# A change to a kernel

A Trainium2 kernel in raw Bass. Each change is traced through the code before it is run; then its result is given, and at the end why.

## The inputs

From the reference program:

~~~python
kernel_name = 'mk_gnn_resnorm_d2_gnn_r8_21c742'
_drawn_inputs = setup_inputs
def setup_inputs(seed: int=0):
    np.random.seed(seed)
    _w = jnp.asarray
    def _rec_inputs():
        import jax
        import jax.numpy as jnp
        _gk = jax.random.key(seed)
        x = -0.0003019 + 1 * jax.random.normal(jax.random.fold_in(_gk, 1), (2500, 1024), jnp.float32)
        src = jax.random.randint(jax.random.fold_in(_gk, 2), (80000,), 0, 2500, jnp.int32)
        dst = jnp.minimum((2500 * jax.random.uniform(jax.random.fold_in(_gk, 3), (80000,)) ** 2.0).astype(jnp.int32), 19999)
        _o = jnp.argsort(dst, stable=True)
        src = src[_o]
        dst = dst[_o]
        edge_weight = jax.random.uniform(jax.random.fold_in(_gk, 12), (80000,), jnp.float32, 0.0, 0.999998)
        return (x, src, dst, edge_weight)
    x, src, dst, edge_weight = _rec_inputs()
    def _L0_gnn_setup():
        import jax, jax.numpy as jnp
        import numpy as np
        N, IN_FEAT, OUT_FEAT, HEADS, E = (2500, 1024, 256, 4, 40000)
        NEG_SLOPE = 0.2
        key = jax.random.key(seed)
        k1, k2, k3, k4, k5, k6 = jax.random.split(key, 6)
        h = jax.random.normal(k1, (N, IN_FEAT), dtype=jnp.float32)
        src = jax.random.randint(k2, (E,), 0, N, dtype=jnp.int32)
        dst = jax.random.randint(k3, (E,), 0, N, dtype=jnp.int32)
        W = jax.random.normal(k4, (HEADS, IN_FEAT, OUT_FEAT), dtype=jnp.float32) * (1.0 / np.sqrt(IN_FEAT))
        a_l = jax.random.normal(k5, (HEADS, OUT_FEAT), dtype=jnp.float32) * (1.0 / np.sqrt(OUT_FEAT))
        a_r = jax.random.normal(k6, (HEADS, OUT_FEAT), dtype=jnp.float32) * (1.0 / np.sqrt(OUT_FEAT))
        return {'h': h, 'W': W, 'a_l': a_l, 'a_r': a_r, 'src': src, 'dst': dst}
    _L0_gnn_all = _L0_gnn_setup()
    _L0_gnn_in = {k: v for k, v in _L0_gnn_all.items() if k in ('W', 'a_l', 'a_r')}
    del _L0_gnn_all
    def _L1_gnn_setup():
        import jax, jax.numpy as jnp
        import numpy as np
        N_NODES = 2500
        N_EDGES = 40000
        F_IN = 1024
        F_OUT = 1024
        key = jax.random.key(seed)
        k1, k2, k3, k4, k5 = jax.random.split(key, 5)
        x = jax.random.normal(k1, (N_NODES, F_IN), dtype=jnp.float32)
        std = 1.0 / np.sqrt(F_OUT)
        W = jax.random.uniform(k2, (F_IN, F_OUT), minval=-std, maxval=std, dtype=jnp.float32)
        edge_w = jax.random.uniform(k3, (N_EDGES,), dtype=jnp.float32)
        src = jax.random.randint(k4, (N_EDGES,), 0, N_NODES, dtype=jnp.int32)
        dst = jax.random.randint(k5, (N_EDGES,), 0, N_NODES, dtype=jnp.int32)
        return {'x': x, 'W': W, 'edge_w': edge_w, 'src': src, 'dst': dst}
    _L1_gnn_all = _L1_gnn_setup()
    _L1_gnn_in = {k: v for k, v in _L1_gnn_all.items() if k in ('W',)}
    del _L1_gnn_all
    return {'x': x, 'src': src, 'dst': dst, 'edge_weight': edge_weight, 'L0_gnn_W': _L0_gnn_in['W'], 'L0_gnn_a_l': _L0_gnn_in['a_l'], 'L0_gnn_a_r': _L0_gnn_in['a_r'], 'L1_gnn_W': _L1_gnn_in['W']}
def setup_inputs(seed=0):
    import zlib
    import numpy as np
    out = dict(_drawn_inputs(seed))
    spreads = {}
    factors = {}
    for name, (base, spread) in spreads.items():
        noise = np.random.default_rng([zlib.crc32(name.encode()), seed]).standard_normal(out[name].shape)
        drawn = base * np.exp(spread * noise) if base else spread * noise
        out[name] = jnp.asarray(drawn.astype(out[name].dtype))
    for name, factor in factors.items():
        out[name] = (out[name] * factor).astype(out[name].dtype)
    return out
~~~

## The kernel

This version passes the check below. Parts that the changes do not touch are left out, as marked.

~~~python
import concourse.bass as bass
from concourse import mybir
from contextlib import ExitStack
def gat_gcn_resnorm(nc, x, src, dst, edge_weight, W0, a_l, a_r, W1, out):
    f32, f32r = mybir.dt.float32, mybir.dt.float32r
    bf16, f16, i32 = mybir.dt.bfloat16, mybir.dt.float16, mybir.dt.int32
    ALU, ACT, AX = mybir.AluOpType, mybir.ActivationFunctionType, mybir.AxisListType
    N, F = x.shape
    H, _, FH = W0.shape
    E = src.shape[0]
    T = 125
    NT = N // T
    KF = F // 128
    HALF = F // 2
    FA = FH + 1
    C = E // 128
    CB = C // T
    WD = 25
    WC = WD * NT
    WT = T // WD
    NW = N // WD
    SUBS = (13, 12)
    NS = len(SUBS)
    SUB0 = [sum(SUBS[:k]) for k in range(NS)]
    NB = 2 * NS * WT
    BATCH = 3
    PAIR = 2
    CPAD = C + 2 * PAIR - 1
    PARTS = 3
    R = PARTS * H
# ... lines 31 to 34 left out
    ROUNDS_MAX = NW * NS * C
    PER_TILE = WT * NS
# ... lines 37 to 45 left out
    x_t = x.rearrange("(t p) f -> t p f", p=T)
    out_t = out.rearrange("(t p) f -> t p f", p=T)
    def tile_of(dram, t):
        return dram[bass.ds(t, 1)].rearrange("o p f -> (o p) f")
    ctx = ExitStack()
    with ctx:
        def sem(name):
            return ctx.enter_context(nc.semaphore(name))
        SIZE = {f32: 4, f32r: 4, i32: 4, bf16: 2, f16: 2}
        BASE = (nc.sbuf_base + 31) // 32 * 32
        LIMIT = nc.sbuf_top - BASE
        class Region:
            def __init__(self, at):
                self.at = at
            def __call__(self, name, shape, dt=f32):
                n = SIZE[dt]
                for d in shape[1:]:
                    n *= d
                self.at = (self.at + 31) // 32 * 32
                t = nc.alloc_sbuf_tensor_at(name, shape, dt, offset=BASE + self.at)
                self.at += n
                assert self.at <= LIMIT, (name, self.at)
                return t
# ... lines 69 to 78 left out
        low = l0("low", [128, CPAD])
        weight = [l0(f"weight{j}", [128, CPAD]) for j in range(PARTS)]
        ranges = l0("ranges", [1, (NT + 1) * NB], i32)
        iota = l0("iota", [128, WC], f16)
        lane = l0("lane", [128, 1])
        rng = l0("rng", [128, 8])
        rng_i = l0("rng_i", [128, 2 * NS], i32)
        elr = l0("elr", [128, NT, 2 * H])
        part_f = l0("part_f", [128, NT, 2, H])
        elc = l0("elc", [128, NT, 2, 2 * R], bf16)
        lrow = l0("lrow", [128, NT, 2, T], bf16)
        block_mask = l0("block_mask", [128, H, T], bf16)
        z = l0("z", [T, NT, H, FA])
        after_z = l0.at
        prodp = Region(after_z)
        w_hi = prodp("w_hi", [128, KF, F], f32r)
        w_lo = prodp("w_lo", [128, KF, F], f32r)
        acol = [prodp(f"acol{n}", [128, F]) for n in range(2)]
        prod = prodp("prod", [T, F])
        xt = [prodp(f"xt{b}", [T, F]) for b in range(2)]
        xT_hi = [prodp(f"xT_hi{b}", [128, KF, T], f32r) for b in range(2)]
        xT_lo = [prodp(f"xT_lo{b}", [128, KF, T], f32r) for b in range(2)]
        hit = prodp("hit", [128, 2, C])
        spread_r = prodp("spread_r", [128, 2, C])
        iota_f = prodp("iota_f", [128, C])
        prep = Region(after_z - 4 * NT * H * FA)
        raw_i = prep("raw_i", [T, 2, CB, 128], i32)
        whi_r = prep("parts_b", [T, CB, 128], bf16)
        edge = prep("edge", [T, 9, CB, 128])
        w_raw = prep("w_raw", [128, KF, F])
        assert prep.at <= after_z
        prep1 = Region(after_z + 4 * KF * F)
        diag = prep1("diag", [T, 2 * CB, T])
# ... lines 112 to 114 left out
        agg = Region(after_z)
        count = agg("count", [T, 2, NT, T])
        wsum = agg("wsum", [T, NT, T])
        absent = agg("absent", [T, NT, WD])
# ... lines 119 to 122 left out
        qc = agg("qc", [T, 2, 2 * R], bf16)
        qrow = agg("qrow", [128, 2, H, T], bf16)
        e_both = [agg(f"e_both{j}", [T, 2, H * T]) for j in range(2)]
        e_max = [agg(f"e_max{j}", [T, H * T]) for j in range(2)]
        prob = [agg(f"prob{j}", [T, H, T]) for j in range(4)]
        class Hots:
            def __init__(self, name, chunks):
                self.s = agg(f"{name}_s", [128, chunks, T], bf16)
                self.d = agg(f"{name}_d", [128, chunks, max(SUBS) * NT], bf16)
                self.w = [agg(f"{name}_w{j}", [128, chunks, T], bf16) for j in range(PARTS)]
        batch_hots = [Hots(f"batch{b}", BATCH) for b in range(2)]
        pair_hots = [Hots(f"pair{b}", PAIR) for b in range(2)]
# ... lines 135 to 142 stand in the diff
        w1_lo = l1p("w1_lo", [128, KF, HALF], f32r)
# ... lines 144 to 151 stand in the diff
        GS = NT // NG
        w2_hi = [l1a(f"w2_hi{g}", [T, GS, T], f32r) for g in range(NG)]
        w2_lo = [l1a(f"w2_lo{g}", [T, GS, T], f32r) for g in range(NG)]
        yres = [l1a(f"yres{b}", [T, F]) for b in range(2)]
        ysum = l1a("ysum", [T, F])
        ynew = l1a("ynew", [T, F])
        ps = ctx.enter_context(nc.psum_tensor("ps", [128, 8, 512], f32))
        COUNT, WSUM, SCORE = 4, 5, 6
        EL_BANKS = (0, 1, 2, 3, SCORE)
        assert 2 * NT == 8 * len(EL_BANKS)
        def bf_view(bank):
            return ps[:, bank, :].bitcast(bf16)
# ... lines 164 to 173 stand in the diff
        S = {n: sem(n) for n in names}
        block = ctx.enter_context(nc.Block())
        def load_bounds(eng, regs, tile):
            eng.load(regs, ranges[0:1, bass.ds(NB * tile, NB)])
        def first_of(eng, regs, n):
            return eng.snap(regs[2 * n], min_val=0, max_val=C - BATCH)
        def end_of(eng, regs, n):
            return eng.snap(regs[2 * n + 1], min_val=0, max_val=C)
        @block.sync
        def _(sp):
# ... lines 184 to 186 left out
            for b, arrived in enumerate((S["x0_in"], S["x1_in"])):
                sp.dma_start(xt[b][:, :], x_t[b]).then_inc(arrived, 16)
            for h in range(H):
                sp.dma_start(w_raw[:, :, h * FH:(h + 1) * FH],
# ... lines 191 to 206 stand in the diff
                sp.wait_ge(S["w2_out"], 16 * t + 16)
                sp.sem_inc(S["wsum_free"], 1)
            def rows_in_out(t):
                sp.wait_ge(S["xsum_made"], t + 1)
                sp.dma_start(tile_of(xraw_dram, t), xsum[:, :]).then_inc(S["xsum_out"], 16)
                sp.wait_ge(S["xsum_out"], 16 * t + 16)
                sp.sem_inc(S["xsum_free"], 1)
            def residual_in(t):
                sp.wait_ge(S["res_free"], t + 1)
                sp.dma_start(xres[:, :], tile_of(x_t, t)).then_inc(S["res_in"], 16)
            sp.sem_inc(S["wsum_free"], 1)
            sp.sem_inc(S["xsum_free"], 1)
            weights_out(0)
            with sp.Fori(0, NT - 1) as t:
                residual_in(t)
                weights_out(t + 1)
                rows_in_out(t)
# ... lines 224 to 238 stand in the diff
                        sp.dma_start(yt[b][:, :], tile_of(xraw_dram, 2 * i + b)).then_inc(arrived, 16)
            sp.wait_ge(S["sup_lo_made"], 2 * NT)
            sp.wait_ge(S["sup_hi_made"], 2 * NT)
            arrived1 = (S["w2_in0"], S["w2_in1"])
            def tile_in(t, b):
                sp.dma_start(w2_raw[b].rearrange("p s d -> p (s d)"), tile_of(w2_dram, t)).then_inc(arrived1[b], 16)
                sp.dma_start(yres[b][:, :], tile_of(xraw_dram, t)).then_inc(arrived1[b], 16)
            def tile_out(t):
                sp.wait_ge(S["l1_made"], t + 1)
                sp.dma_start(tile_of(out_t, t), ynew[:, :]).then_inc(S["l1_out"], 16)
                sp.wait_ge(S["l1_out"], 16 * t + 16)
                sp.sem_inc(S["l1_free"], 1)
            sp.sem_inc(S["l1_free"], 1)
# ... lines 252 to 262 left out
        def _(pool):
            n = [0]
            def link(ins):
                n[0] += 1
                ins.then_inc(S["const_self"], 1)
                pool.wait_ge(S["const_self"], n[0])
# ... lines 269 to 283 left out
            link(pool.memset(lrow[:], 0.0))
            pool.sem_inc(S["const_made"], 1)
            pool.wait_ge(S["z_kept"], NT)
            pool.wait_ge(S["z_kept_act"], NT)
# ... lines 288 to 294 stand in the diff
            batches = pool.alloc_register("pool_batches")
            pool.reg_mov(batches, 0)
            more = pool.alloc_register("pool_more")
            pairs = pool.alloc_register("pool_pairs")
            pool.reg_mov(pairs, 0)
            links = pool.alloc_register("pool_links")
            pool.reg_mov(links, 0)
            tops = pool.alloc_register("pool_tops")
            pool.reg_mov(tops, 0)
            def weigh(hots, c, chunks, done):
                pool.tensor_tensor(hots.w[2][:, :, :], hots.s[:, :, :],
# ... lines 306 to 312 stand in the diff
                pool.reg_add(more, regs[2 * n], BATCH)
# ... lines 314 to 323 stand in the diff
                                   elr[0:T, :, 0:H].rearrange("p s (h o) -> p h s o", o=1).to_broadcast([T, H, NT, WD]),
                                   ALU.add).then_inc(S["reach_made"], 1)
            def windows(a):
                for n in range(PER_TILE):
                    rest(n)
                    if n + 1 < PER_TILE:
                        batch(n + 1)
                    else:
                        load_bounds(pool, regs, a + 1)
                        batch(0)
                    if n >= NS and n % NS == 0:
                        reaches(a, n // NS - 1)
                reaches(a, WT - 1)
            def softmax_rows(a):
# ... lines 338 to 342 left out
                def link_a(ins):
# ... lines 344 to 347 left out
                    pool.wait_ge(S["chain_pool"], pool.snap(links, min_val=0, max_val=NT * POOL_LINKS) + n)
# ... lines 349 to 352 left out
                pool.wait_ge(S["top_made"], pool.snap(tops, min_val=0, max_val=NT) + 1)
# ... lines 354 to 368 left out
                pool.sem_inc(S["q_made"], 1)
# ... lines 370 to 381 left out
        def turn(pe, tiles, arrived, done, t, b, turned):
            pe.wait_ge(arrived[b], done)
            for k in range(KF):
                last = pe.transpose(ps[:, k // 4, (k % 4) * T:(k % 4 + 1) * T],
                                    tiles[b][:, k * 128:(k + 1) * 128], ident[0:T, 0:T])
            last.then_inc(turned, 1)
        @block.tensor
        def _(pe):
            pe.wait_ge(S["const_made"], 1)
            pe.wait_ge(S["edge_made"], 1)
            for a in range(2 + PARTS):
                if a == 4:
                    pe.wait_ge(S["edge_kept"], 1)
                for b in range(CB):
                    last = pe.transpose(ps[:, 2 * (a % 4) + b // 3, (b % 3) * T:(b % 3 + 1) * T], edge[:, 1 + a, b, :], ident[0:T, 0:T])
                last.then_inc(S["edge_turned"], 1)
            pe.wait_ge(S["diag_made"], 1)
            for a in range(2):
                for b in range(CB):
                    last = pe.matmul(ps[0:T, 2 + 2 * a + b // 3, (b % 3) * T:(b % 3 + 1) * T], ones[0:T, 0:T],
                                     diag[:, a * CB + b, :], start=True, stop=True)
            last.then_inc(S["range_spread"], 1)
# ... lines 404 to 406 left out
            def features(i, final):
                for b in range(2):
# ... lines 409 to 412 left out
                    for n in range(2):
                        pe.wait_ge(S["w_lo_made"], n + 1)
                        at = slice(n * HALF, (n + 1) * HALF)
                        for k in range(KF):
                            last = three_products(pe, ps[0:T, 2 + 2 * b + n, :], xT_hi[b][:, k, :], xT_lo[b][:, k, :],
                                                  w_hi[:, k, at], w_lo[:, k, at], k == 0, k == KF - 1)
                    last.then_inc(S["product"], 1)
# ... lines 420 to 426 left out
            pe.sem_inc(S["batch_used"], 2)
            pe.sem_inc(S["pair_used"], 2)
            pe.sem_inc(S["agg_done"], 4)
            regs = [pe.alloc_register(f"pe_bound{k}") for k in range(NB)]
            more = pe.alloc_register("pe_more")
            pairs = pe.alloc_register("pe_pairs")
            pe.reg_mov(pairs, 0)
            def count_chunks(hots, chunks, k, value, sems, first):
                made, w_act, w_pool, used = sems
                at = slice(SUB0[k] * NT, (SUB0[k] + SUBS[k]) * NT)
# ... lines 437 to 442 left out
                for c in range(chunks):
                    for j in range(PARTS):
                        last = pe.matmul(ps[0:T, WSUM, at], hots.w[j][:, c, :], hots.d[:, c, 0:SUBS[k] * NT],
                                         start=first and c == 0 and j == 0, stop=True, skip_group_check=True)
                last.then_inc(S[used], 1)
            def part_of_window(a, n):
                if n % NS == 0:
                    pe.wait_ge(S["bank_kept"], WT * a + n // NS + 1)
# ... lines 451 to 459 left out
            def turn_peaks(a):
                pe.wait_ge(S["peak_made"], a + 1)
                pe.wait_ge(S["bank_kept"], WT * a + WT + 1)
                for h in range(H):
                    last = pe.transpose(ps[0:T, COUNT, h * T:(h + 1) * T], peak[:, h, :], ident[0:T, 0:T])
                last.then_inc(S["peak_turned"], 1)
            def turn_logits(a):
                pe.wait_ge(S["q_made"], a + 1)
                for v in range(2):
                    last = pe.transpose(bf_view(WSUM)[0:2 * R, v * 128:v * 128 + T], qc[:, v, :], ident_b[0:T, 0:T])
                last.then_inc(S["q_turned"], 1)
            def scores(t, s):
                pe.wait_ge(S["exp_done"], NT * t + s + 1)
                for v in range(2):
                    last = pe.matmul(ps[0:T, SCORE + v, 0:H * T], lrow[:, s, v, :],
                                     qrow[:, v].rearrange("p h d -> p (h d)"), start=True, stop=True)
                last.then_inc(S["scores"], 1)
            def attend(t, s):
                pe.wait_ge(S["prob_done"], NT * t + s + 3)
                for h in range(H):
                    if s == 0:
                        pe.wait_ge(S["agg_kept"], H * t + h + 1)
                    last = pe.matmul(ps[0:T, h, 0:FA], prob[s % 4][:, h, :], z[:, s, h, :],
                                     start=(s == 0), stop=(s == NT - 1))
                last.then_inc(S["agg_done"], 1)
# ... lines 485 to 501 left out
            for n in range(PER_TILE):
                part_of_window(0, n)
                if n == 3:
                    pe.wait_ge(S["elc_made"], 1)
                    for m in range(2 * NT):
                        last = pe.transpose(bf_view(EL_BANKS[m // 8])[0:2 * R, (m % 8) * 128:(m % 8) * 128 + T],
                                            elc[0:T, m // 2, m % 2, :], ident_b[0:T, 0:T])
                    last.then_inc(S["el_turned"], 1)
# ... lines 510 to 515 left out
            with pe.Fori(0, NT - 1) as t:
                load_bounds(pe, regs, t + 1)
                tile(t, True)
            tile(NT - 1, False)
            pe.wait_ge(S["agg_kept"], H * NT + H)
# ... lines 521 to 527 stand in the diff
                    for b in range(2):
                        t = 2 * i + b
                        pe.wait_ge(S["yT_lo_made"], NT * n + t + 1)
                        if not (final and b):
                            pe.wait_ge(S["y_norm"], NT * n + t + 2)
                            turn(pe, yt, ys, 16 * (NT // 2) * n + 16 * i + 16 + 16 * b, t + 1, 1 - b, S["y_turned"])
                        for k in range(KF):
                            last = three_products(pe, ps[0:T, 2 + b, :], yT_hi[b][:, k, :], yT_lo[b][:, k, :],
                                                  w1_hi[:, k, :], w1_lo[:, k, :], k == 0, k == KF - 1)
                        last.then_inc(S["y_product"], 1)
                with pe.Fori(0, NT // 2 - 1) as i:
                    features1(i, False)
                features1(NT // 2 - 1, True)
            pe.wait_ge(S["sup_lo_made"], 2 * NT)
            pe.sem_inc(S["group_used"], NG)
            with pe.Fori(0, NT // 2) as i:
                for b in range(2):
                    t = 2 * i + b
                    pe.wait_ge(S["l1_agg_kept"], t + 1)
                    for g in range(NG):
# ... lines 548 to 556 stand in the diff
        def _(act):
            def turned_hi(turned, t, xT, made):
                act.wait_ge(turned, t)
                act.activation(xT.rearrange("p (a k) n -> p a (k n)", a=2), ps[:, 0:2, 0:KF // 2 * T], ACT.Copy).then_inc(made, 1)
            act.wait_ge(S["weights_in"], 16 * H)
            for n in range(2):
                at = slice(n * HALF, (n + 1) * HALF)
                act.activation(w_hi[:, :, at], w_raw[:, :, at], ACT.Copy).then_inc(S["w_hi_made"], 1)
            turned_hi(S["turned"], 1, xT_hi[0], S["xT_hi_made"])
            def features(i, final):
                for b in range(2):
# ... lines 568 to 571 left out
                    act.activation(z[:, bass.ds(t, 1), H // 2:, 0:FH].rearrange("p o h f -> p (o h) f"),
                                   ps[0:T, 3 + 2 * b, :].rearrange("p (h f) -> p h f", h=H // 2), ACT.Copy).then_inc(S["z_kept_act"], 1)
            with act.Fori(0, NT // 2 - 1) as i:
# ... lines 575 to 578 left out
            act.sem_inc(S["bank_kept"], 1)
            act.sem_inc(S["exp_done"], 1)
            regs = [act.alloc_register(f"act_bound{k}") for k in range(NB)]
            more = act.alloc_register("act_more")
            pairs = act.alloc_register("act_pairs")
# ... lines 584 to 601 stand in the diff
                if w == 0:
                    act.wait_ge(S["wsum_free"], a + 1)
                act.wait_ge(S["batch_used"], PER_TILE * a + NS * w + NS + 2)
                act.wait_ge(S["pair_used"], act.snap(pairs, min_val=0, max_val=ROUNDS_MAX) + 2)
                at = slice(w * WD, (w + 1) * WD)
                act.activation(count[:, bass.ds(par, 1), :, at].rearrange("p o s d -> p d (o s)"),
                               ps[0:T, COUNT, 0:WC].rearrange("p (d s) -> p d s", d=WD), ACT.Copy)
                act.activation(wsum[:, :, at].rearrange("p s d -> p d s"),
                               ps[0:T, WSUM, 0:WC].rearrange("p (d s) -> p d s", d=WD), ACT.Copy).then_inc(S["bank_kept"], 1)
            def exps(t, s):
                act.wait_ge(S["scores"], NT * t + s + 1)
                act.wait_ge(S["emax_done"], NT * t + s + 1)
                act.activation(e_both[s % 2][:, :, :], ps[0:T, SCORE:SCORE + 2, 0:H * T], ACT.Exp).then_inc(S["exp_done"], 1)
# ... lines 615 to 621 left out
            def tile(t, counting):
                for n, (s0, s1) in enumerate(SHARE):
                    if counting:
                        count_ahead(t + 1, n)
                    for s in range(s0, s1):
# ... lines 627 to 630 left out
                        if counting and s == s0 and n % NS == NS - 1:
                            keep_banks(t + 1, (t + 1) & 1, n // NS)
            load_bounds(act, regs, 0)
            batch(0, 0)
            for n in range(PER_TILE):
                count_ahead(0, n)
                if n % NS == NS - 1:
                    keep_banks(0, 0, n // NS)
            for s in range(AHEAD):
                exps(0, s)
            with act.Fori(0, NT - 1) as t:
                tile(t, True)
            tile(NT - 1, False)
# ... lines 644 to 649 stand in the diff
                        t = 2 * i + b
# ... lines 651 to 657 stand in the diff
                features1(NT // 2 - 1, True)
            act.wait_ge(S["sup_lo_made"], 2 * NT)
            arrived1 = (S["w2_in0"], S["w2_in1"])
            def split_hi(t, b, arrivals):
                act.wait_ge(arrived1[b], 32 * arrivals)
                for g in range(NG):
                    act.wait_ge(S["group_used"], NG * t + g + 1)
                    act.activation(w2_hi[g][:, :, :], w2_raw[b][:, GS * g:GS * g + GS, :], ACT.Copy).then_inc(S["w2_hi_made"], 1)
            def pair(i, final):
                for b in range(2):
                    t = 2 * i + b
                    if not (final and b):
# ... lines 670 to 677 left out
        def _(dve):
            n_chain = [0]
            def link(ins):
                n_chain[0] += 1
                ins.then_inc(S["chain"], 1)
                dve.wait_ge(S["chain"], n_chain[0])
# ... lines 684 to 704 left out
            dve.sem_inc(S["edge_made"], 1)
# ... lines 706 to 711 left out
            for a, to in enumerate((low, key, *weight)):
# ... lines 713 to 716 left out
                if a == 3:
                    dve.sem_inc(S["edge_kept"], 1)
                    dve.sem_inc(S["diag_made"], 1)
# ... lines 720 to 727 left out
            dve.sem_inc(S["edge_kept"], 1)
            def turned_lo(hi_made, value, xT_h, xT_l, made):
                dve.wait_ge(hi_made, value)
                dve.tensor_tensor(xT_l.rearrange("p (a k) n -> p a (k n)", a=2), ps[:, 0:2, 0:KF // 2 * T],
                                  xT_h.rearrange("p (a k) n -> p a (k n)", a=2).bitcast(f32), ALU.subtract).then_inc(made, 1)
            for n in range(2):
                at = slice(n * HALF, (n + 1) * HALF)
                dve.wait_ge(S["w_hi_made"], n + 1)
                dve.tensor_tensor(w_lo[:, :, at], w_raw[:, :, at], w_hi[:, :, at].bitcast(f32), ALU.subtract).then_inc(S["w_lo_made"], 1)
# ... lines 737 to 741 left out
            def find_ranges():
                for k in range(NS):
# ... lines 744 to 750 left out
                    link(dve.tensor_scalar(hit[0:NW, 0], iota_f[0:NW, 0:C], -1.0, 1.0 * C, ALU.mult, ALU.add))
                    link(dve.tensor_tensor(hit[0:NW, 0], hit[0:NW, 0], hit[0:NW, 1], ALU.mult))
                    link(dve.tensor_reduce(rng[0:NW, 3:4], hit[0:NW, 0], AX.X, ALU.max))
                    link(dve.tensor_scalar(rng[0:NW, 4:5], rng[0:NW, 3:4], -1.0, 1.0 * C, ALU.mult, ALU.add))
                    link(dve.tensor_scalar(rng[0:NW, 5:6], rng[0:NW, 4:5], 1.0 * (C - BATCH), None, ALU.min))
                    link(dve.tensor_scalar(rng[0:NW, 6:7], rng[0:NW, 5:6], 1.0 * BATCH, None, ALU.add))
                    link(dve.tensor_tensor(rng[0:NW, 6:7], rng[0:NW, 6:7], rng[0:NW, 2:3], ALU.max))
                    link(dve.tensor_copy(rng_i[0:NW, 2 * k:2 * k + 2], rng[0:NW, 5:7]))
                dve.sem_inc(S["range_out"], 1)
            def features(i, link_i, begin=False, final=False):
                for b in range(2):
# ... lines 762 to 773 stand in the diff
                        link_i(dve.tensor_tensor(prod.rearrange("p (h f) -> p h f", h=H), z_t,
                                                 acol[n][0:T].rearrange("p (h f) -> p h f", h=H), ALU.mult))
                        link_i(dve.tensor_reduce(elr[0:T, bass.ds(t, 1), n * H:(n + 1) * H].rearrange("p o h -> p (o h)"),
                                                 prod.rearrange("p (h f) -> p h f", h=H), AX.X, ALU.add))
            EL_LINKS = 8
            features(0, link, begin=True)
            with dve.Fori(1, NT // 2 - 1) as i:
                link_i, m = linker(EL_LINKS, i - 1)
                features(i, link_i)
# ... lines 783 to 789 stand in the diff
            dve.sem_inc(S["absent_made"], 1)
# ... lines 791 to 797 stand in the diff
            regs = [dve.alloc_register(f"dve_bound{k}") for k in range(NB)]
# ... lines 799 to 821 stand in the diff
                if n + 1 < PER_TILE:
                    batch(a, n + 1)
                else:
                    dve.wait_ge(S["batch_made"], PER_TILE * a + PER_TILE)
                    dve.wait_ge(S["pair_made"], dve.snap(pairs, min_val=0, max_val=ROUNDS_MAX) + 1)
                    link_t(dve.tensor_scalar(key[:, 0:C], key[:, 0:C], -1.0 * T * NT, None, ALU.add))
                    load_bounds(dve, regs, a + 1)
                    batch(a + 1, 0)
            def no_edge(a, par, w):
                dve.wait_ge(S["bank_kept"], WT * a + w + 2)
                dve.wait_ge(S["reach_made"], WT * a + w + 1)
                dve.tensor_scalar(absent[:, :, :], count[:, bass.ds(par, 1), :, w * WD:(w + 1) * WD].rearrange("p o s d -> p (o s) d"), 0.0, -BIG,
                                  ALU.is_equal, ALU.mult).then_inc(S["absent_made"], 1)
            def peaks(a, w):
                dve.wait_ge(S["reach_made"], WT * a + w + 2)
                dve.tensor_reduce(peak[:, :, w * WD:(w + 1) * WD], reach.rearrange("p h s d -> p h d s"), AX.X,
                                  ALU.max).then_inc(S["peak_part"], 1)
                if w == WT - 1:
                    dve.wait_ge(S["peak_part"], WT * a + WT + 1)
                    dve.sem_inc(S["peak_made"], 1)
# ... lines 842 to 845 left out
            def logits(a):
                dve.wait_ge(S["q_turned"], a + 1)
                for v in range(2):
                    last = dve.tensor_tensor(qrow[0:2 * R, v],
                                             bf_view(WSUM)[0:2 * R, v * 128:v * 128 + T].rearrange("p (o n) -> p o n", o=1).to_broadcast([2 * R, H, T]),
                                             block_mask[0:2 * R], ALU.mult)
                last.then_inc(S["qrow_made"], 1)
# ... lines 853 to 855 left out
            def probs(t, par, s):
# ... lines 857 to 859 left out
                dve.scalar_tensor_tensor(prob[s % 4][:, :, :], e_max[s % 2].rearrange("p (h d) -> p h d", h=H), 1.0,
                                         count[:, bass.ds(par, 1), s, :].to_broadcast([T, H, T]),
                                         ALU.min, ALU.mult).then_inc(S["prob_done"], 1)
            def rows(t, link_t):
# ... lines 864 to 869 left out
                dve.wait_ge(S["xsum_free"], t + 1)
                for h in range(H):
                    last = dve.scalar_tensor_tensor(xsum[:, h * FH:(h + 1) * FH], ps[0:T, h, 0:FH], small[0:T, 7, h:h + 1],
                                                    xres[:, h * FH:(h + 1) * FH], ALU.mult, ALU.add).then_inc(S["agg_kept"], 1)
                dve.wait_ge(S["agg_kept"], H * t + 2 * H)
                dve.sem_inc(S["xsum_made"], 1)
            def row_stats(t, link_t):
                for n in range(2):
                    link_t(dve.bn_stats(stats[0:T, n, :], xsum[:, n * HALF:(n + 1) * HALF]))
                dve.sem_inc(S["res_free"], 1)
# ... lines 880 to 910 left out
            def logit_parts():
                link(dve.tensor_copy(part_f[0:T, :, 0, :], elr[0:T, :, 0:H]))
                link(dve.tensor_scalar(part_f[0:T, :, 1, :], elr[0:T, :, 0:H], SLOPE, None, ALU.mult))
                for j in range(PARTS):
                    part = elc[0:T, :, :, R + j * H:R + (j + 1) * H]
                    link(dve.tensor_copy(part, part_f[0:T]))
                    if j < PARTS - 1:
                        link(dve.tensor_tensor(part_f[0:T], part_f[0:T], part, ALU.subtract))
                dve.sem_inc(S["elc_made"], 1)
            def keep_turned_parts():
                dve.wait_ge(S["el_turned"], 1)
                for n in range(2 * NT // 8):
                    link(dve.tensor_copy(lrow[0:2 * R, 4 * n:4 * n + 4].rearrange("p t v n -> p (t v) n"),
                                         bf_view(EL_BANKS[n])[0:2 * R, :].rearrange("p (a n) -> p a n", a=8)[:, :, 0:T]))
# ... lines 925 to 930 stand in the diff
                    logit_parts()
                if n == 5:
                    keep_turned_parts()
                if n >= NS and n % NS == 0:
                    no_edge(0, 0, n // NS - 1)
                if n >= NS and n % NS == 1:
                    peaks(0, n // NS - 1)
# ... lines 938 to 946 left out
            assert m[0] == LINKS, m[0]
# ... lines 948 to 952 left out
            dve.sem_inc(S["rstd_var"], 1)
            dve.wait_ge(S["rstd_std"], 1)
            link(dve.reciprocal(rstd[0:T, :], rstd[0:T, :]))
            dve.wait_ge(S["xsum_free"], NT + 1)
            def normed(t):
# ... lines 958 to 976 stand in the diff
                        t = 2 * i + b
                        if not (final and b):
                            turned_lo(S["yT_hi_made"], NT * n + t + 2, yT_hi[1 - b], yT_lo[1 - b], S["yT_lo_made"])
# ... lines 980 to 988 stand in the diff
                features1(NT // 2 - 1, True)
            dve.sem_inc(S["l1_agg_kept"], 2)
            dve.wait_ge(S["sup_lo_made"], 2 * NT)
            arrived1 = (S["w2_in0"], S["w2_in1"])
            def split_lo(t, b, arrivals):
                dve.wait_ge(arrived1[b], 32 * arrivals)
                for g in range(NG):
                    dve.wait_ge(S["w2_hi_made"], NG * t + g + 1)
                    dve.tensor_tensor(w2_lo[g][:, :, :], w2_raw[b][:, GS * g:GS * g + GS, :], w2_hi[g][:, :, :].bitcast(f32),
                                      ALU.subtract).then_inc(S["w2_lo_made"], 1)
            def rows1(t, b, link_1):
# ... lines 1000 to 1002 left out
                for n in range(2):
                    last = dve.tensor_tensor(ysum[:, n * HALF:(n + 1) * HALF], ps[0:T, 2 * b + n, :],
# ... lines 1005 to 1008 left out
                dve.sem_inc(S["l1_agg_kept"], 1)
# ... lines 1010 to 1014 left out
                dve.tensor_scalar(ynew[:, :], ysum[:, :], moments1[0:T, 0:1], spread[0:T, 2:3], ALU.subtract,
                                  ALU.mult).then_inc(S["l1_made"], 1)
# ... lines 1017 to 1031 left out
def kernel(**inputs):
# ... lines 1033 to 1037 left out
    for name in _INS:
        a = np.ascontiguousarray(inputs[name])
        arrays[f"in_{name}"] = a
        args.append(nc.dram_tensor(f"in_{name}", a.shape, mybir.dt.from_np(a.dtype), kind="ExternalInput").ap())
# ... lines 1042 to 1045 left out
~~~

## The check

Each version is built for the chip and then run in the instruction-level simulator with its race detector on. The run must end, and the outputs must be finite and agree with the reference within bounds. A version can fail by a data race, a semaphore race, a deadlock, NaN or inf, wrong values, a read of memory that it has not written, or a refusal by the build. The simulator fills memory that was never written with NaN and refuses most reads of bytes that still belong to an earlier tile.

## Change 1, to the kernel above

~~~diff
--- before.py
+++ after.py
@@ -135,8 +135,11 @@
         xres = agg("xres", [T, F])
         xsum = agg("xsum", [T, F])
         l1 = Region(every.at)
-        sup_hi = l1("sup_hi", [T, NT, F], f32r)
-        sup_lo = l1("sup_lo", [T, NT, F], f32r)
+        sup_hi, sup_lo = [], []
+        for n in range(2):
+            sup_hi.append(l1(f"sup_hi{n}", [T, NT, HALF], f32r))
+            second_lo = l1.at
+            sup_lo.append(l1(f"sup_lo{n}", [T, NT, HALF], f32r))
         after_sup = l1.at
         l1p = Region(after_sup)
         w1_hi = l1p("w1_hi", [128, KF, HALF], f32r)
@@ -144,8 +147,8 @@
         yt = [l1p(f"yt{b}", [T, F]) for b in range(2)]
         yT_hi = [l1p(f"yT_hi{b}", [128, KF, T], f32r) for b in range(2)]
         yT_lo = [l1p(f"yT_lo{b}", [128, KF, T], f32r) for b in range(2)]
-        w1raw = Region(l1p.at - 4 * 4 * KF * T)
-        w1_raw = w1raw("w1_raw", [128, KF // 2, HALF])
+        w1_raw = [Region(max(agg.at, (LIMIT - 4 * KF * HALF) // 32 * 32))("w1_raw0", [128, KF, HALF]),
+                  Region(second_lo)("w1_raw1", [128, KF, HALF])]
         l1a = Region(after_sup)
         w2_raw = [l1a(f"w2_raw{b}", [T, NT, T]) for b in range(2)]
         NG = 4
@@ -164,10 +167,10 @@
         names = """edges_in weights_in attn_in const_made const_self range_out range_in
             edge_made edge_turned edge_kept diag_made range_spread w_hi_made w_lo_made elr_made
             x0_in x1_in turned xT_hi_made xT_lo_made product z_kept z_kept_act elc_made el_turned lrow_made
-            batch_made batch_w_act batch_w_pool batch_used pair_made pair_w_act pair_w_pool pair_used bank_kept absent_made reach_made peak_part wsum_free w2_out
+            batch_s_made batch_made batch_w_act batch_w_pool batch_used pair_s_made pair_made pair_w_act pair_w_pool pair_used bank_kept absent_made reach_made peak_part wsum_free w2_out
             peak_made peak_turned top_made q_made q_turned qrow_made scores exp_done emax_done prob_done
             agg_done agg_kept res_in res_free xsum_made xsum_out xsum_free chain chain_pool
-            rstd_var rstd_std w1_in w1_split
+            rstd_var rstd_std w1_in w1_hi_made w1_split
             y0_in y1_in y_norm y_turned yT_hi_made yT_lo_made y_product sup_hi_made sup_lo_made
             w2_in0 w2_in1 w2_hi_made w2_lo_made group_used l1_agg l1_agg_kept l1_var l1_std l1_made l1_out
             l1_free""".split()
@@ -191,16 +194,20 @@
                              W0[h].rearrange("(k p) f -> p k f", p=128)).then_inc(S["weights_in"], 16)
             for n, a in enumerate((a_l, a_r)):
                 sp.dma_start(acol[n][:, :], a.rearrange("(o h) f -> o (h f)", o=1).to_broadcast([128, F])).then_inc(S["attn_in"], 16)
+            with sp.Fori(1, NT // 2) as i:
+                for b, arrived in enumerate((S["x0_in"], S["x1_in"])):
+                    sp.wait_ge(S["turned"], 2 * i + b - 1)
+                    sp.dma_start(xt[b][:, :], tile_of(x_t, 2 * i + b)).then_inc(arrived, 16)
             sp.wait_ge(S["range_out"], 1)
             sp.dma_start(range_dram, rng_i[0:NW, :]).then_inc(S["range_in"], 16)
             sp.wait_ge(S["range_in"], 16)
             sp.dma_start(ranges[:, 0:NT * NB], range_dram.rearrange("(o w) r -> o (w r)", o=1)).then_inc(S["range_in"], 16)
-            with sp.Fori(1, NT // 2) as i:
-                for b, arrived in enumerate((S["x0_in"], S["x1_in"])):
-                    sp.wait_ge(S["turned"], 2 * i + b - 1)
-                    sp.dma_start(xt[b][:, :], tile_of(x_t, 2 * i + b)).then_inc(arrived, 16)
+            def w1_half_in(n):
+                sp.dma_start(w1_raw[n][:, :, :], W1.rearrange("(k p) f -> p k f", p=128)[:, :, n * HALF:(n + 1) * HALF]).then_inc(S["w1_in"], 16)
             sp.wait_ge(S["z_kept"], NT)
             sp.wait_ge(S["z_kept_act"], NT)
+            sp.wait_ge(S["elr_made"], 1)
+            w1_half_in(0)
             def weights_out(t):
                 sp.wait_ge(S["bank_kept"], WT * t + WT + 1)
                 sp.dma_start(tile_of(w2_dram, t), wsum.rearrange("p s d -> p (s d)")).then_inc(S["w2_out"], 16)
@@ -224,15 +231,9 @@
             residual_in(NT - 1)
             rows_in_out(NT - 1)
             sp.wait_ge(S["rstd_var"], 1)
+            sp.wait_ge(S["xsum_free"], NT + 1)
+            w1_half_in(1)
             for n in range(2):
-                for m in range(2):
-                    if 2 * n + m:
-                        sp.wait_ge(S["w1_split"], 2 * n + m)
-                    if n and not m:
-                        sp.wait_ge(S["sup_lo_made"], NT)
-                        sp.wait_ge(S["sup_hi_made"], NT)
-                    sp.dma_start(w1_raw[:, :, :],
-                                 W1.rearrange("(m k p) f -> m p k f", m=2, p=128)[m, :, :, n * HALF:(n + 1) * HALF]).then_inc(S["w1_in"], 16)
                 with sp.Fori(0, NT // 2) as i:
                     for b, arrived in enumerate((S["y0_in"], S["y1_in"])):
                         sp.wait_ge(S["y_turned"], NT * n + 2 * i + b + 1)
@@ -288,7 +289,6 @@
             link(pool.memset(qc[:], 1.0))
             link(pool.memset(qrow[:], 0.0))
             pool.sem_inc(S["const_made"], 1)
-            pool.wait_ge(S["elr_made"], 1)
             pool.wait_ge(S["range_in"], 32)
             pool.sem_inc(S["reach_made"], 1)
             regs = [pool.alloc_register(f"pool_bound{k}") for k in range(NB)]
@@ -306,7 +306,7 @@
                                    weight[2][:, bass.ds(c, chunks)].rearrange("p (c o) -> p c o", o=1).to_broadcast([128, chunks, T]),
                                    ALU.mult).then_inc(done, 1)
             def batch(n):
-                pool.wait_ge(S["batch_made"], pool.snap(batches, min_val=0, max_val=NW * NS) + 1)
+                pool.wait_ge(S["batch_s_made"], pool.snap(batches, min_val=0, max_val=NW * NS) + 1)
                 pool.reg_add(batches, batches, 1)
                 weigh(batch_hots[n % 2], first_of(pool, regs, n), BATCH, S["batch_w_pool"])
             def rest(n):
@@ -314,10 +314,11 @@
                 with pool.If_lt(more, regs[2 * n + 1]):
                     with pool.Fori(pool.snap(more, min_val=BATCH, max_val=C), end_of(pool, regs, n), 2 * PAIR) as c:
                         for b in range(2):
-                            pool.wait_ge(S["pair_made"], pool.snap(pairs, min_val=0, max_val=ROUNDS_MAX) + 2)
+                            pool.wait_ge(S["pair_s_made"], pool.snap(pairs, min_val=0, max_val=ROUNDS_MAX) + 2)
                             pool.reg_add(pairs, pairs, 1)
                             weigh(pair_hots[b], pool.snap(c + b * PAIR, min_val=0, max_val=CPAD - PAIR), PAIR, S["pair_w_pool"])
             def reaches(a, w):
+                pool.wait_ge(S["elr_made"], 1)
                 pool.wait_ge(S["absent_made"], WT * a + w + 2)
                 pool.wait_ge(S["peak_part"], WT * a + w + 1)
                 pool.tensor_tensor(reach[:, :, :, :], absent.rearrange("p (o s) d -> p o s d", o=1).to_broadcast([T, H, NT, WD]),
@@ -521,7 +522,6 @@
             ys = (S["y0_in"], S["y1_in"])
             pe.sem_inc(S["y_turned"], 2)
             for n in range(2):
-                pe.wait_ge(S["w1_split"], 2 * n + 2)
                 pe.wait_ge(S["y_norm"], NT * n + 1)
                 turn(pe, yt, ys, 16 * (NT // 2) * n + 16, 0, 0, S["y_turned"])
                 def features1(i, final):
@@ -548,9 +548,8 @@
                         pe.wait_ge(S["w2_lo_made"], NG * t + g + 1)
                         for s in range(GS):
                             for n in range(2):
-                                at = slice(n * HALF, (n + 1) * HALF)
                                 last = three_products(pe, ps[0:T, 2 * b + n, :], w2_hi[g][:, s, :], w2_lo[g][:, s, :],
-                                                      sup_hi[:, GS * g + s, at], sup_lo[:, GS * g + s, at],
+                                                      sup_hi[n][:, GS * g + s, :], sup_lo[n][:, GS * g + s, :],
                                                       g == 0 and s == 0, g == NG - 1 and s == GS - 1)
                         last.then_inc(S["group_used"], 1)
         @block.scalar
@@ -584,18 +583,18 @@
             act.reg_mov(pairs, 0)
             def weigh(hots, c, chunks, done):
                 for i in range(chunks):
-                    for j in range(2):
+                    for j in range(1 if chunks == PAIR and i == 0 else 0, 2):
                         last = act.activation(hots.w[j][:, i, :], hots.s[:, i, :], ACT.Copy, scale=weight[j][:, bass.ds(c + i, 1)])
                 last.then_inc(done, 1)
             def batch(a, n):
-                act.wait_ge(S["batch_made"], PER_TILE * a + n + 1)
+                act.wait_ge(S["batch_s_made"], PER_TILE * a + n + 1)
                 weigh(batch_hots[n % 2], first_of(act, regs, n), BATCH, S["batch_w_act"])
             def rest(n):
                 act.reg_add(more, regs[2 * n], BATCH)
                 with act.If_lt(more, regs[2 * n + 1]):
                     with act.Fori(act.snap(more, min_val=BATCH, max_val=C), end_of(act, regs, n), 2 * PAIR) as c:
                         for b in range(2):
-                            act.wait_ge(S["pair_made"], act.snap(pairs, min_val=0, max_val=ROUNDS_MAX) + 2)
+                            act.wait_ge(S["pair_s_made"], act.snap(pairs, min_val=0, max_val=ROUNDS_MAX) + 2)
                             weigh(pair_hots[b], c + b * PAIR, PAIR, S["pair_w_act"])
                             act.reg_add(pairs, pairs, 1)
             def keep_banks(a, par, w):
@@ -644,6 +643,12 @@
             act.wait_ge(S["rstd_var"], 1)
             act.activation(rstd[0:T, :], rstd[0:T, :], ACT.Sqrt).then_inc(S["rstd_std"], 1)
             for n in range(2):
+                act.wait_ge(S["w1_in"], 16 * n + 16)
+                act.wait_ge(S["y_product"], NT) if n else act.wait_ge(S["xsum_free"], NT + 1)
+                for m in range(2):
+                    at = slice(m * KF // 2, (m + 1) * KF // 2)
+                    act.activation(w1_hi[:, at, :], w1_raw[n][:, at, :], ACT.Copy).then_inc(S["w1_hi_made"], 1)
+                act.wait_ge(S["w1_split"], 2 * n + 2)
                 turned_hi(S["y_turned"], NT * n + 3, yT_hi[0], S["yT_hi_made"])
                 def features1(i, final):
                     for b in range(2):
@@ -651,7 +656,7 @@
                         if not (final and b):
                             turned_hi(S["y_turned"], NT * n + t + 4, yT_hi[1 - b], S["yT_hi_made"])
                         act.wait_ge(S["y_product"], NT * n + t + 1)
-                        act.activation(sup_hi[:, bass.ds(t, 1), n * HALF:(n + 1) * HALF].rearrange("p o f -> p (o f)"),
+                        act.activation(sup_hi[n][:, bass.ds(t, 1), :].rearrange("p o f -> p (o f)"),
                                        ps[0:T, 2 + b, :], ACT.Copy).then_inc(S["sup_hi_made"], 1)
                 with act.Fori(0, NT // 2 - 1) as i:
                     features1(i, False)
@@ -762,12 +767,15 @@
                     t = 2 * i + b
                     if not (final and b):
                         turned_lo(S["xT_hi_made"], t + 2, xT_hi[1 - b], xT_lo[1 - b], S["xT_lo_made"])
-                    if begin and b == 0:
+                    if begin and b == 1:
                         find_ranges()
                     dve.wait_ge(S["product"], t + 1)
-                    z_t = z[:, bass.ds(t, 1), :, 0:FH].rearrange("p o h f -> p (o h) f")
                     dve.tensor_copy(z[:, bass.ds(t, 1), 0:H // 2, 0:FH].rearrange("p o h f -> p (o h) f"),
                                     ps[0:T, 2 + 2 * b, :].rearrange("p (h f) -> p h f", h=H // 2)).then_inc(S["z_kept"], 1)
+                    if not (final and b):
+                        el_er(t, link_i)
+            def el_er(t, link_i):
+                    z_t = z[:, bass.ds(t, 1), :, 0:FH].rearrange("p o h f -> p (o h) f")
                     dve.wait_ge(S["z_kept"], t + 1)
                     dve.wait_ge(S["z_kept_act"], t + 1)
                     for n in range(2):
@@ -783,7 +791,6 @@
             assert m[0] == EL_LINKS, m[0]
             n_chain[0] += EL_LINKS * (NT // 2 - 2)
             features(NT // 2 - 1, link, final=True)
-            dve.sem_inc(S["elr_made"], 1)
             dve.wait_ge(S["z_kept_act"], NT)
             dve.wait_ge(S["const_made"], 2)
             dve.wait_ge(S["range_in"], 32)
@@ -791,7 +798,7 @@
             dve.sem_inc(S["peak_part"], 1)
             dve.sem_inc(S["res_free"], 1)
             dve.sem_inc(S["agg_kept"], H)
-            for signal in ("pair_made", "pair_w_act", "pair_w_pool"):
+            for signal in ("pair_s_made", "pair_made", "pair_w_act", "pair_w_pool"):
                 dve.sem_inc(S[signal], 1)
             dve.sem_inc(S["prob_done"], 2)
             dve.sem_inc(S["emax_done"], 2)
@@ -799,23 +806,28 @@
             more = dve.alloc_register("dve_more")
             pairs = dve.alloc_register("dve_pairs")
             dve.reg_mov(pairs, 0)
-            def make_hots(hots, c, chunks, n, done):
+            def make_hots(hots, c, chunks, n, done_s, done):
                 w, k = n // NS, n % NS
+                if chunks == PAIR:
+                    dve.tensor_scalar(hots.w[0][:, 0, :], iota[:, 0:T], low[:, bass.ds(c, 1)], weight[0][:, bass.ds(c, 1)],
+                                      ALU.is_equal, ALU.mult)
                 for i in range(chunks):
-                    dve.tensor_scalar(hots.s[:, i, :], iota[:, 0:T], low[:, bass.ds(c + i, 1)], None, ALU.is_equal)
+                    last = dve.tensor_scalar(hots.s[:, i, :], iota[:, 0:T], low[:, bass.ds(c + i, 1)], None, ALU.is_equal)
+                last.then_inc(done_s, 1)
+                for i in range(chunks):
                     last = dve.tensor_scalar(hots.d[:, i, 0:SUBS[k] * NT], iota[:, 0:SUBS[k] * NT],
                                              1.0 * (w * WD + SUB0[k]) * NT, key[:, bass.ds(c + i, 1)], ALU.add, ALU.is_equal)
                 last.then_inc(done, 1)
             def batch(a, n):
                 dve.wait_ge(S["batch_used"], PER_TILE * a + n + 1)
-                make_hots(batch_hots[n % 2], first_of(dve, regs, n), BATCH, n, S["batch_made"])
+                make_hots(batch_hots[n % 2], first_of(dve, regs, n), BATCH, n, S["batch_s_made"], S["batch_made"])
             def rest(n):
                 dve.reg_add(more, regs[2 * n], BATCH)
                 with dve.If_lt(more, regs[2 * n + 1]):
                     with dve.Fori(dve.snap(more, min_val=BATCH, max_val=C), end_of(dve, regs, n), 2 * PAIR) as c:
                         for b in range(2):
                             dve.wait_ge(S["pair_used"], dve.snap(pairs, min_val=0, max_val=ROUNDS_MAX) + 1)
-                            make_hots(pair_hots[b], c + b * PAIR, PAIR, n, S["pair_made"])
+                            make_hots(pair_hots[b], c + b * PAIR, PAIR, n, S["pair_s_made"], S["pair_made"])
                             dve.reg_add(pairs, pairs, 1)
             def count_ahead(a, n, link_t):
                 rest(n)
@@ -925,6 +937,8 @@
                 dve.sem_inc(S["lrow_made"], 1)
             load_bounds(dve, regs, 0)
             batch(0, 0)
+            el_er(NT - 1, link)
+            dve.sem_inc(S["elr_made"], 1)
             for n in range(PER_TILE):
                 count_ahead(0, n, link)
                 if n == 1:
@@ -958,19 +972,18 @@
                 return moments[0:T, bass.ds(t, 1), 0:1].rearrange("p o m -> p (o m)"), rstd[0:T, bass.ds(t, 1)]
             ys = (S["y0_in"], S["y1_in"])
             for n in range(2):
-                for m in range(2):
-                    dve.wait_ge(S["w1_in"], 16 * (2 * n + m) + 16)
-                    at = slice(m * KF // 2, (m + 1) * KF // 2)
-                    link(dve.tensor_copy(w1_hi[:, at, :], w1_raw[:, :, :]))
-                    link(dve.tensor_tensor(w1_lo[:, at, :], w1_raw[:, :, :], w1_hi[:, at, :].bitcast(f32), ALU.subtract))
-                    dve.sem_inc(S["w1_split"], 1)
                 def norm(t, b, count_in):
                     dve.wait_ge(ys[b], count_in)
                     mean, r = normed(t)
                     dve.tensor_scalar(yt[b][:, :], yt[b][:, :], mean, r, ALU.subtract, ALU.mult).then_inc(S["y_norm"], 1)
                 first_in = 16 * (NT // 2) * n + 16
-                for b in range(2):
-                    norm(b, b, first_in)
+                norm(0, 0, first_in)
+                for m in range(2):
+                    dve.wait_ge(S["w1_hi_made"], 2 * n + m + 1)
+                    at = slice(m * KF // 2, (m + 1) * KF // 2)
+                    dve.tensor_tensor(w1_lo[:, at, :], w1_raw[n][:, at, :], w1_hi[:, at, :].bitcast(f32),
+                                      ALU.subtract).then_inc(S["w1_split"], 1)
+                norm(1, 1, first_in)
                 turned_lo(S["yT_hi_made"], NT * n + 1, yT_hi[0], yT_lo[0], S["yT_lo_made"])
                 def features1(i, final):
                     for b in range(2):
@@ -980,9 +993,8 @@
                         if not final:
                             norm(t + 2, b, first_in + 16 * i + 16)
                         dve.wait_ge(S["sup_hi_made"], NT * n + t + 1)
-                        at = slice(n * HALF, (n + 1) * HALF)
-                        dve.tensor_tensor(sup_lo[:, bass.ds(t, 1), at].rearrange("p o f -> p (o f)"), ps[0:T, 2 + b, :],
-                                          sup_hi[:, bass.ds(t, 1), at].rearrange("p o f -> p (o f)").bitcast(f32),
+                        dve.tensor_tensor(sup_lo[n][:, bass.ds(t, 1), :].rearrange("p o f -> p (o f)"), ps[0:T, 2 + b, :],
+                                          sup_hi[n][:, bass.ds(t, 1), :].rearrange("p o f -> p (o f)").bitcast(f32),
                                           ALU.subtract).then_inc(S["sup_lo_made"], 1)
                 with dve.Fori(0, NT // 2 - 1) as i:
                     features1(i, False)
~~~

### Trace

1. Hunks in order.
   - `sup_hi`/`sup_lo` become two halves each. `w1_raw` becomes two full-K buffers, at the top of SBUF and at `second_lo`.
   - New semaphores: `batch_s_made`, `pair_s_made`, `w1_hi_made`.
   - SP: x loads go before the range traffic, W1 half 0 after `elr_made`, half 1 after `xsum_free`.
   - Pool: the `elr_made` wait moves into `reaches`; `weigh` waits on the `_s_made` pair.
   - PE: `w1_split` wait removed, `sup` indexing changed.
   - ACT: waits on `_s_made`, skips one pair weight, writes `w1_hi`.
   - DVE: `find_ranges` at b == 1; `el_er` split off, its last tile run after `batch(0, 0)`; hots made s first; `w1_lo` split between two norms.

2. Constants: N=2500, F=1024, T=125, NT=20, KF=8, HALF=512, C=625, R=12, PER_TILE=10. The four `sup` buffers are 20*512*4 = 40960 bytes each, 163840 in total as before, so `after_sup` is unchanged.

3. Can the moved x loads starve the ranges? The SP loop waits for `turned` up to 2*9+1-1 = 18. PE needs `xT_lo_made`; DVE gives it and does not wait for `range_in` until features are over. `range_out` is raised in the first `features`, and SP reaches it after the loop. No cycle.

4. Chain counts: `el_er` links 2 per n, 4 per tile. A middle trip has two tiles, 8 = `EL_LINKS`. The last `features` links 4, and `el_er(NT - 1, link)` 4 more. Its reads of z follow `z_kept` 20 and `z_kept_act` 20. Counts agree.

5. Pairs: DVE writes `hots.w[0][:, 0, :]` after `pair_used`, and ACT skips exactly i=0, j=0 for PAIR. PE reads all w under made, act and pool counts. `pair_s_made` is seeded with 1 and waited at pairs+2; `batch_s_made` has seed 0 and wait 1. Two pointer scalars, both fp32, in one DVE op are legal. This closes at `last.then_inc(done, 1)`, which follows the w[0] write.

6. Does anything written from `batch(0, 0)` onward share bytes with what `el_er(19)` still uses? It reads `acol[0]`, `acol[1]` and writes `prod`, all in `prodp = Region(after_z)`. The hots live in `agg = Region(after_z)`, the same base.
   - prodp: `w_hi` 0..32768, `w_lo` ..65536, `acol0` 65536..69632, `acol1` ..73728, `prod` ..77824.
   - agg: `count` 0..20000, `wsum` ..30000, `absent` 30016..32016, then lines 119 to 122, left out.
   - After those: `qc` 96, `qrow` 2000, `e_both` 8000, `e_max` 4000, `prob` 8000, about 22.1 KB.
   - `reach` is [T,4,20,25], 8000 bytes at the default f32, and `peak` is [T,4,125], 2000 bytes. Neither is declared in a printed line.
   With both in the gap, `batch0` starts near 64.1 KB: s 768 bytes, d 1568, then three w of 768. It ends near 68.8 KB. d crosses 65536 and the w buffers lie inside `acol0`.

7. Could the unseen lines move `batch0` clear of 65536..77824? Upwards it needs over 13 KB more.
   - The passing l1p already needs `every.at` + 163840 + 32768 + 8192 + 16000 = `every.at` + 220800 bytes, so LIMIT is near 224 KiB.
   - Printed l0 entries plus one `key` put `after_z` near 112 KB or more.
   - agg ends near `after_z` + 87.8 KB + the extra. `w1_raw0` needs 16384 bytes above it, so an extra above about 12 KB would trip `assert self.at <= LIMIT`.
   Downwards it needs over 3 KB less. `reach` cannot fit in the roughly 3 KB of l0 slack, so only a 16-bit `reach` would do it. On the printed default dtype the overlap stands.

8. What orders the accesses?
   - Before the change, DVE ran all `el_er` first, and Pool waited for `elr_made`.
   - Now DVE issues `batch(0, 0)`, whose d write has no wait before `el_er` reads `acol[0]`. The Trainium skill's Vector engine page says that DRAIN does not make a same-engine read-after-write safe.
   - ACT waits only for `batch_s_made` >= 1 and writes w[0], w[1]; Pool writes w[2]. `elr_made` now guards only `reaches`. DVE meanwhile multiplies by `acol[n]`. Nothing orders those writes and reads.
   The coefficients are overwritten as well, so `elr` for tile 19 would be wrong too.

9. W1 half 0 lands at about LIMIT-16384, over old `xT_lo1`, `hit`, `spread_r` and `iota_f`. `z_kept` 20 and `elr_made` come first, so those users are done. Later it overlays yT, but ACT's `w1_split` 2n+2 precedes the first `yT_hi` write. Half 1 lies in `sup_lo[1]`, which is first written after that half is split. Placement holds.

10. `w1_in`: half 0 adds 16 and half 1 adds 16, with no wait by SP on the first. ACT waits for 16 at n=0 after `rstd_var`, and SP may already have issued half 1.
   The Trainium skill's DMA page says that completion is not FIFO per issuing engine, and that two DMAs in flight on one semaphore can fill each other's count. The wait for 16 can therefore be met by mixed increments. The removed code waited for `w1_split` between loads. This is a second fault, late in the run.

11. `w1_hi` reuse at n=1: ACT waits for `y_product` 20 before overwriting, so PE is done. DVE `w1_lo` waits for `w1_hi_made` 3, after that. PE lost its `w1_split` wait, but `yT_lo_made` 20n+1 comes after both splits: DVE waits for `yT_hi_made`, which ACT raises only after `w1_split` 2n+2. `norm(0, 0)` needs y0, which SP sends without W1. No cycle.

12. Weighing: the engine-side overlap of `batch_hots[0]` with `acol`/`prod` is met first, at the opening window. It depends on `reach` having its default width. The shared `w1_in` count stands on printed lines but comes much later. The forecast is a data race between hots writes and the delayed `el_er(NT - 1)`, with a semaphore race next in rank.

Verdict before the run: it fails with a data race (chance of passing: 17 in 100).

### Result

The version failed with a data race.

~~~text
RaceCondition: Single-core race (core 0)
READ(acol0_74) without proper synchronization with prior op WRITE(batch0_d_112) which is DVE instruction #197, but this READ is only synchronized with DVE instructions through #193.
Prior Instruction I-7259 : DVE TensorScalarPtr out=[dt.bfloat16@batch0_d_112_set:[[780, 128], [1, 260]]] in=[dt.float16@iota_62_set:[[500, 128], [1, 260]], 0, dt.float32@key_56_set:R[DVE_tmp_7260][[628, 128], [1, 1]]] op0=AluOpType.add reverse0=False op1=AluOpType.is_equal reverse1=False apply_transpose=False is_tensor_scalar_addr=False is_scalar_tensor_tensor=False is_tensor_tensor_scan=False negate_second_output=False 
Current Instruction I-7270 : DVE TensorTensor wait:S[z_kept_act]>=20 out=[dt.float32@prod_76_set:[[1024, 125], [1, 1024]]] in=[dt.float32@z_71_set+19532:[[20560, 125], [257, 4], [1, 256]], dt.float32@acol0_74_set:[[1024, 125], [1, 1024]]] op=AluOpType.mult  update:S[chain]++1
~~~

## Trying a fix

Steps 6 and 8 found it: DVE #197 writes `batch0_d_112`, I-7270 reads overlapping `acol0_74`, synchronized only through #193. Moving `acol` and `prod` behind `xt` and `xT` keeps the delayed `el_er`. Step 10's shared `w1_in` count gets a wait.

~~~diff
--- before.py
+++ after.py
@@ -94,9 +94,9 @@
         w_hi = prodp("w_hi", [128, KF, F], f32r)
         w_lo = prodp("w_lo", [128, KF, F], f32r)
-        acol = [prodp(f"acol{n}", [128, F]) for n in range(2)]
-        prod = prodp("prod", [T, F])
         xt = [prodp(f"xt{b}", [T, F]) for b in range(2)]
         xT_hi = [prodp(f"xT_hi{b}", [128, KF, T], f32r) for b in range(2)]
         xT_lo = [prodp(f"xT_lo{b}", [128, KF, T], f32r) for b in range(2)]
+        acol = [prodp(f"acol{n}", [128, F]) for n in range(2)]
+        prod = prodp("prod", [T, F])
         hit = prodp("hit", [128, 2, C])
         spread_r = prodp("spread_r", [128, 2, C])
@@ -233,4 +233,5 @@
             sp.wait_ge(S["rstd_var"], 1)
             sp.wait_ge(S["xsum_free"], NT + 1)
+            sp.wait_ge(S["w1_in"], 16)
             w1_half_in(1)
             for n in range(2):
~~~

`acol` and `prod` now span 89728 to 102016 past `after_z`, while `batch0` likely ends near 68.8 KB. The total is unchanged. `batch0` then covers `xt0`, whose readers precede `product` 20. The first W1 half may cover `prod`, but waits for `elr_made`. The new SP wait orders the second `w1_in` increment after the first. Left-out regions, or a later fault that the first one hid, remain the risk. Chance of passing: 77 in 100.

The patched version passed the check.

The run confirms that the two hunks together remove the reported race and let the check finish; the patched version was not run on a chip. The layout move cures the fault and keeps the delayed `el_er(NT - 1, link)`. The `w1_in` wait was not tested alone, so its need is not proven by a run; it gives up issuing the second W1 load while the first is in flight. The forecast's end of `batch0` rested on left-out lines.

## Why change 1 failed

A same-engine read after a write needs synchronisation, as the message asks and the Trainium skill's Vector engine page says. A wait alone would not help: the write comes first in program order, so the coefficients are already replaced.

In the passing kernel every tile's attention products ran before `batch(0, 0)`. A chip would be harmed: `elr` of tile 19 would be computed from overwritten coefficients (not run).

The trace in hindsight. The forecast before the first run was right, and by the real cause. Steps 6 and 8 decided it, and their conclusion holds. Step 8's sentence that `elr_made` now guards only `reaches` is false: it also guards SP's first W1 load, as step 9 uses. Step 12 names `acol`/`prod`, but by step 6's own figures `batch_hots[0]` ends inside `acol0` and does not reach `prod`. Step 6's figures leave out most of the 32-byte padding, and `small` and `q`: with these, and `reach` and `peak` at 8000 and 2000 bytes, `batch0` starts at 64480 and ends near 69.1 KB, not near 64.1 and 68.8 KB. Steps 6 and 7 rested on unprinted `reach`, `peak` and `key`; the message settles that the buffers overlap. Step 5 relied on PE waits in left-out lines, step 3 partly so, and step 9 on an estimated LIMIT. Step 10's second fault, two loads counted on `w1_in`, was not reached by the failing run. The patched version does not have it: SP waits for 16 before it issues the second load, so that load's increment is ordered after the ones that ACT's first wait counts.

To carry over. When a change delays the last reads of a buffer past the first writes of a phase whose region starts at the same base, add up both layouts in bytes and check that each write of the new phase either misses the late-read buffers or is ordered after their last read. When it lets two DMA loads be in flight, check that they do not share a semaphore whose partial count is waited on, unless the increments which that wait does not count are ordered after the wait or after the increments that it counts.
